# A change to a kernel

A Trainium2 kernel in raw Bass. Each change is traced through the code before it is run; then its result is given, and at the end why.

## The inputs

The reference program's inputs, by name, type and shape:

~~~text
x: float32 [16, 64, 256]
ctx_2048: float32 [16, 1601, 256]
itok_BxS_0_1023: int32 [16, 64]
L0_xattn_W_kvc: float32 [256, 64]
L0_xattn_W_dq: float32 [256, 96]
L0_xattn_W_uq: float32 [96, 2048]
L0_xattn_W_qr: float32 [96, 1024]
L0_xattn_W_uk: float32 [64, 2048]
L0_xattn_W_kr: float32 [64, 64]
L0_xattn_W_uv: float32 [64, 2048]
L0_xattn_W_o: float32 [2048, 256]
L0_attn_Wq: float32 [256, 256]
L0_attn_Wk: float32 [256, 256]
L0_attn_Wv: float32 [256, 256]
L0_attn_Wo: float32 [256, 256]
L0_ffn_w_router: float32 [8, 256]
L0_ffn_wg: float32 [8, 640, 256]
L0_ffn_wu: float32 [8, 640, 256]
L0_ffn_wd: float32 [8, 256, 640]
L0_ffn_sg: float32 [2, 640, 256]
L0_ffn_su: float32 [2, 640, 256]
L0_ffn_sd: float32 [2, 256, 640]
~~~

## The kernel

This version passes the check below. Parts that the changes do not touch are left out, as marked.

~~~python
from contextlib import ExitStack
import numpy as np
import concourse.bass as bass
from concourse import mybir
F32 = mybir.dt.float32
BF16 = mybir.dt.bfloat16
I32 = mybir.dt.int32
U32 = mybir.dt.uint32
ALU = mybir.AluOpType
ACT = mybir.ActivationFunctionType
AX = mybir.AxisListType
P = 128
B, LQ, D = 16, 64, 256
LK = 1601
T = B * LQ
NT = T // P
KT = D // P
TB = P // LQ
H, HD, KVC, QC, R = 16, 128, 64, 96, 64
NP_ = H // 2
LOOKBACK = 8
NEG = -1e30
XSCALE = float(1.0 / np.sqrt(np.float32(HD + R)))
EPS = 1e-5
DH = D // H
SSCALE = 1.0 / LQ ** 0.5
E, TOPK, I, NSH = 8, 2, 640, 2
IC = I // P
CA = 3 * P
WX = KT * 2 * I + IC * D
NU = (T * TOPK + E * (P - 1)) // P
# ... lines 32 to 38 stand in the diff
HEAD = {"reload": 32, "stats": 3, "power": 1, "norm": 1, "xT": 1, "xT_out": 1, "qc": 1, "qc_out": 1,
        "y": 1, "y_out": 1, "rotate": 2, "qT": 1, "qT_out": 1}
CHUNK = {"ctx": 64, "window": 4, "kv": 1, "kv_out": 1, "krotate": 2, "kT": 1, "kT_out": 1}
for _b in range(TB):
    CHUNK |= {f"scores{_b}": 1, f"max{_b}": 4, f"exp{_b}": 1, f"pT{_b}": 1, f"pT_out{_b}": 1,
              f"values{_b}": 1, f"sum{_b}": 2}
# ... lines 45 to 50 stand in the diff
def build(nc, dram):
    with ExitStack() as ctx:
        def sb(name, shape, dt=F32):
            return ctx.enter_context(nc.sbuf_tensor(name, shape, dt))
# ... lines 55 to 72 stand in the diff
            at = [0]
            def cut(*shape):
                n = int(np.prod(shape))
                part = store[:, at[0]:at[0] + n]
                at[0] += n
                letters = "abcd"[:len(shape)]
                return part.rearrange(f"p ({' '.join(letters)}) -> p {' '.join(letters)}",
                                      **dict(zip(letters[1:], shape[1:])))
            return cut
        cut = carve(w_shared[:].rearrange("p e n -> p (e n)"))
        w_uq, w_uk, w_uv, w_o = cut(H, QC), cut(H, KVC), cut(H, KVC), cut(H, D)
# ... lines 84 to 92 stand in the diff
        a_wv = cut_b(KT, D)
        a_wo = cut_b(2, D)
        x_sb = sb("x_sb", [P, NT, D])
        bn = sb("bn", [P, 6])
        mv1 = sb("mv1", [P, 2])
        eps = sb("eps", [P, 2])
        xr = sb("xr", [P, D])
        mv = sb("mv", [P, NT, 2])
        rstd = sb("rstd", [P, NT])
        xn = sb("xn", [P, D])
        xnT = sb("xnT", [P, KT, P])
        qcT = sb("qcT", [QC, P])
        ctxT = cut_b(TB, KT, P)
# ... lines 106 to 123 left out
        pr = cut_b(NP_, TB, LQ)
        srec = sb("srec", [P, NP_, TB])
        On = ctxT[:, 0].rearrange("p k t -> p (k t)").rearrange("p (b n c) -> p b n c", b=TB, n=NP_)
        OT = ctxT[:, 1].rearrange("p h (b q) -> p h b q", b=TB)
        seg_row_i = Pb[0:1, 0].rearrange("p n k -> p (n k)").bitcast(I32)
        seg_row = Pb[0:1, 1].rearrange("p n k -> p (n k)")
        far = sb("far", [1, 4])
        far_i = sb("far_i", [1, 1], I32)
        top_s = sb("top_s", [P, TB, NP_])
        new_s = sb("new_s", [P, TB, NP_])
        fade = sb("fade", [P, TB, NP_])
        g_mv = sb("g_mv", [P, 2])
        g_rstd = sb("g_rstd", [P, 1])
# ... lines 137 to 149 stand in the diff
        score = sb("score", [P, NT, E])
        rest = sb("rest", [P, NT, E])
        pref = sb("pref", [P, NT, E])
        pick = sb("pick", [P, TOPK, NT, E])
# ... lines 154 to 169 left out
        zeros = sil[:, 0:NU * D // ZC]
        dist = xT_all[:, :, 0, :]
        acc = xn3[:].rearrange("p n d -> p (n d)")[:, 0:TB * NP_ * (KVC + 1)].rearrange(
            "p (b n c) -> p b n c", b=TB, n=NP_)
        gdist = xT_all[:, 0, 0, :]
        prT = xn3[:].rearrange("p n d -> p (n d)")[:, 0:NP_ * P].rearrange("p (n t) -> p n t", n=NP_)
        hid = sb("hid", [P, I])
        kT = hid[:, 0:KT * P].rearrange("p (k t) -> p k t", k=KT)
# ... lines 178 to 180 left out
        names = """tiles_sent row_in far_ready g_step moe_in zero_set zeroed ws_in wr_in late_in c_xn3 c_xT_ps c_xT lg_ps lg e_done
            picked_done rank_ps slots_done scattered xs_in uxT_ps uxT ga_ps gb_ps sil_a sil_b hid_a hid_b
            hT_ps hT_a hT_b y_ps y_done y_out out_ready""".split()
        (tiles_sent, row_in, far_ready, g_step, moe_in, zero_set, zeroed, ws_in, wr_in, late_in, c_xn3, c_xT_ps, c_xT, lg_ps, lg, e_done,
# ... lines 185 to 191 stand in the diff
            s_ps sub_done p_done pt_ps pt_done u_ps un_done ut_ps ut_done proj_ps x2_done ones_set
# ... lines 193 to 199 stand in the diff
         s_ps, sub_done, p_done, pt_ps, pt_done, u_ps, un_done, ut_ps, ut_done, proj_ps, x2_done, ones_set,
         bxn, bT_ps, bxT_done, bq_ps, bqm, bkv_ps, bk_done, bv_done, bs_ps, bs_used, bmax, bsub, bp_done, bpt_ps,
         bpt_done, bo_ps, bon, bot_done, bproj_ps, x3_done, out_done) = [S[n] for n in names]
        block = ctx.enter_context(nc.Block())
        OC = TB * (2 * DH + 1)
        def bank(b, n=1, cols=512):
            return ps[:, b, 0:cols] if n == 1 else ps[:, b:b + n, 0:cols]
        class Stage:
            def __init__(self, eng, part, name, tile, chunk=0):
                base = {"HEAD": 0, "CHUNK": HEAD_STEPS, "TAIL": HEAD_STEPS + CHUNKS * CHUNK_STEPS}[part]
                self.table = {"HEAD": HEAD, "CHUNK": CHUNK, "TAIL": TAIL}[part]
                self.eng, self.steps = eng, self.table[name]
                self.base = tile * TILE_STEPS + chunk * CHUNK_STEPS + (base + before_stage(self.table, name))
                self.done = 0
                if not isinstance(self.base, int) or self.base > 0:
                    eng.wait_ge(g_step, self.base)
            def step(self, ins):
                self.done += 1
                ins.then_inc(g_step, 1)
                self.eng.wait_ge(g_step, self.base + self.done)
# ... lines 220 to 222 left out
        def chunks(eng, do):
            with eng.Fori(0, CHUNKS - 1) as c:
                do(c, False)
            do(CHUNKS - 1, True)
        def general(eng, tile):
            eng.wait_ge(far_ready, 1)
# ... lines 229 to 235 stand in the diff
        def after(eng, s, count):
            if not isinstance(count, int) or count > 0:
# ... lines 238 to 262 stand in the diff
            slots_flat = dram["x_slots"].rearrange("(p r) d -> p (r d)", p=P)
            n = NU * D // ZC
            for c in range(ZC):
                sp.dma_start(slots_flat[:, c * n:(c + 1) * n], zeros).then_inc(zeroed, 16)
            sp.wait_ge(absorb_m, 1)
            sp.dma_start(w_shared[:], dram["w_shared"]).then_inc(ws_in, 16)
            for e in range(E // 4):
                sp.dma_start(w_routed[:, e, :], dram["w_routed"][e]).then_inc(wr_in, 16)
            def g_tile(i):
                x = dram["x"].rearrange("(n p) d -> n p d", p=P)[i]
                sp.dma_start(xr[:], x).then_inc(g_step, 16)
                sp.dma_start(x_sb[:, i, :], x).then_inc(g_step, 16)
                def g_chunk(c, last):
                    Stage(sp, "CHUNK", "ctx", i, c)
                    rows = slice(LAST, LK) if last else bass.ds(c * P, P)
# ... lines 278 to 280 left out
                    sp.dma_start(gtab[:, 0, :], dram["rope_c_all"][rows, :]).then_inc(g_step, 16)
                    sp.dma_start(gtab[:, 1, :], dram["rope_s_all"][rows, :]).then_inc(g_step, 16)
                chunks(sp, g_chunk)
                sp.wait_ge(g_step, i * TILE_STEPS + TILE_STEPS)
                sp.sem_inc(tiles_sent, 1)
            general(sp, g_tile)
            sp.wait_ge(x2_done, NT)
            sp.wait_ge(win_ready, 1)
            for e in range(E // 2, E):
                sp.dma_start(w_routed[:, e, :], dram["w_routed"][e]).then_inc(late_in, 16)
            sp.wait_ge(x3_done, NT)
            for e in range(E // 4, E // 2):
                sp.dma_start(w_routed[:, e, :], dram["w_routed"][e]).then_inc(late_in, 16)
            def load_slots(u):
                after(sp, uxT_ps, u)
                sp.dma_start(xs[:], x_slots[u]).then_inc(xs_in, 16)
            def store_slots(u):
                sp.wait_ge(y_done, NA + u + 1)
                sp.dma_start(y_slots[u], y_sb[:]).then_inc(y_out, 16)
            x_slots = dram["x_slots"].rearrange("(u p) d -> u p d", p=P)
            y_slots = dram["y_slots"].rearrange("(u p) d -> u p d", p=P)
            sp.wait_ge(scattered, 16 * TOPK * NT)
# ... lines 303 to 309 left out
            for i in range(NT):
                sp.wait_ge(out_ready, i + 1)
                sp.dma_start(dram["out"].rearrange("(n p) d -> n p d", p=P)[i], x_sb[:, i, :]).then_inc(out_done, 16)
            sp.wait_ge(out_done, 16 * NT)
        @block.gpsimd
        def _(pool):
            steps = [0]
            def link(ins):
                steps[0] += 1
                ins.then_inc(pool_step, 1)
                pool.wait_ge(pool_step, steps[0])
            pool.memset(zeros, 0.0).then_inc(zero_set, 1)
            pool.memset(half[:], -0.5).then_inc(ones_set, 1)
            pool.memset(eps[:, 0:1], 0.0).then_inc(ones_set, 1)
            pool.memset(eps[:, 1:2], EPS).then_inc(ones_set, 1)
            pool.memset(kv_ext[:], 1.0).then_inc(ones_set, 1)
            pool.memset(v_ext, 0.0).then_inc(ones_set, 1)
            pool.wait_ge(ones_set, 5)
            for b in range(TB):
                pool.memset(v_ext[b * LQ:(b + 1) * LQ, :, :, b, 2 * DH:], 1.0).then_inc(ones_set, 1)
            pool.wait_ge(ones_set, 7)
# ... lines 331 to 340 stand in the diff
                    stage.end(pool.tensor_tensor(g_rstd[:], g_mv[:, 1:2], half[:, 0:1], ALU.pow))
            general(pool, g_tile)
            def b_subtract(i):
                pool.wait_ge(bmax, i + 1)
                s = sc.rearrange("p n b k -> p (n b) k")
                pool.tensor_tensor(s, s, smx[:].unsqueeze(2).to_broadcast([P, NP_ * TB, LQ]), ALU.subtract).then_inc(bsub, 1)
# ... lines 347 to 353 stand in the diff
            pool.wait_ge(zeroed, 16 * ZC)
            for k in range(TOPK):
                for i in range(NT):
                    pool.indirect_dma_start(dram["x_slots"], bass.IndirectOffsetOnAxis(ap=slot_i[:, k, i:i + 1], axis=0),
                                            xn3[:, i, :], None).then_inc(scattered, 16)
            pool.wait_ge(y_out, 16 * NU)
            pool.wait_ge(scattered, 16 * TOPK * NT)
            for i in range(NT):
                if i >= NA:
                    pool.wait_ge(uxT, NU + i + 1)
                for k in range(TOPK):
                    pool.indirect_dma_start(got[k][:, i, :], None, dram["y_slots"],
                                            bass.IndirectOffsetOnAxis(ap=slot_i[:, k, i:i + 1], axis=0)).then_inc(gathered[i], 16)
        @block.vector
        def _(dve):
            steps = [0, 0]
            def link(ins, base=0):
                steps[0] += 1
                ins.then_inc(dve_step, 1)
                dve.wait_ge(dve_step, base + steps[0])
            def join(i, link_, b, done):
                link_(dve.tensor_tensor(xr[:], x_sb[:, i, :], ps[:, b, 0:D], ALU.add))
                link_(dve.bn_stats(bn[:], xr[:]))
# ... lines 377 to 389 stand in the diff
            lo, hi = slice(0, hr), slice(hr, R)
            def normed(i, count, dst, used_sem, signal, used):
                dve.wait_ge(rstd_ready, count)
                after(dve, used_sem, used)
                dve.tensor_scalar(dst[:], x_sb[:, i, :], mv[:, i, 0:1], rstd[:, bass.ds(i, 1)],
                                  ALU.subtract, ALU.mult).then_inc(signal, 1)
            def rotate_k(tc, nc_, ts, ns):
                dve.tensor_tensor(Ktok[:, :, KVC:], kr_raw[:], tables(tc, nc_, TB), ALU.mult)
                dve.tensor_tensor(kr_t[:, :, lo], kr_raw[:, :, hi], tables(ts, ns, TB, lo), ALU.mult)
                return dve.tensor_tensor(kr_t[:, :, hi], kr_raw[:, :, lo], tables(ts, ns, TB, hi), ALU.mult)
            def rotate_q():
                y = ps[:, 2:4, :].rearrange("p b (h r) -> p (b h) r", r=R)
                dve.tensor_tensor(Qtok[:, :, KVC:], y, tables(rope_c, 0, H), ALU.mult)
# ... lines 403 to 408 left out
            def front_k(i, link_):
                dve.wait_ge(kv_raw, i + 1)
                after(dve, kT_ps, i)
                link_(rotate_k(rope_c, 1, rope_s, 1))
                dve.tensor_tensor(Ktok[:, :, KVC:], Ktok[:, :, KVC:], kr_t[:], ALU.add).then_inc(krope, 1)
            def front_q(i):
                dve.wait_ge(yrope_ps, i + 1)
                after(dve, qt_hi_ps, i)
                rotate_q().then_inc(yrope_used, 1)
                dve.wait_ge(yrope_used, i + 1)
                dve.tensor_tensor(Qtok[:, :, KVC:], Qtok[:, :, KVC:], qr_t, ALU.add).then_inc(qrope, 1)
            def front_qt(i):
                dve.wait_ge(qt_lo_ps, i + 1)
                dve.tensor_copy(QT[:, :, 0:8, :].rearrange("p b h q -> p h b q"),
                                ps[:, 0:2, :].rearrange("p n (h b q) -> p (n h) b q", b=TB, q=LQ)).then_inc(qt_lo, 1)
            def softmax_in(i, b, link_):
# ... lines 425 to 429 left out
                dve.tensor_tensor(Pb[:, b], s, nmx[:, b, :].unsqueeze(2).to_broadcast([P, NP_, P]),
# ... lines 431 to 437 left out
                                  ALU.mult).then_inc(un_done, 1)
            def residual(i, link_):
                dve.wait_ge(proj_ps, i + 1)
# ... lines 441 to 447 stand in the diff
                softmax_in(i, 1, link_)
                if ahead:
                    front_k(i + 1, link_)
                values_out(i, 0, link_)
                if ahead:
                    front_q(i + 1)
                values_out(i, 1, link_)
# ... lines 455 to 467 stand in the diff
            link(dve.tensor_reduce(far[:, 1:2], seg_row, AX.X, ALU.min))
# ... lines 469 to 477 stand in the diff
            with dve.Fori(1, NT - 1) as i:
                n = [0]
                def in_loop(ins):
                    n[0] += 1
                    ins.then_inc(dve_step, 1)
                    dve.wait_ge(dve_step, (i - 1) * K + (base + n[0]))
# ... lines 484 to 488 left out
            def g_tile(i):
                stage = Stage(dve, "HEAD", "stats", i)
# ... lines 491 to 501 left out
                def g_chunk(c, last):
# ... lines 503 to 514 left out
                    for b in range(TB):
# ... lines 516 to 527 left out
                        stage.end(dve.tensor_tensor(a, a, u, ALU.add))
# ... lines 529 to 531 left out
                stage.end(dve.tensor_tensor(Un, acc[:, :, :, 0:KVC], rec[:].unsqueeze(3).to_broadcast([P, TB, NP_, KVC]),
                                            ALU.mult))
                stage = Stage(dve, "TAIL", "join", i)
                stage.step(dve.tensor_tensor(xr[:], x_sb[:, i, :], ps[:, 7, 0:D], ALU.add))
                stage.step(dve.bn_stats(bn[:], xr[:]))
                dve.tensor_tensor(x_sb[:, i, :], x_sb[:, i, :], ps[:, 7, 0:D], ALU.add)
                stage.step(dve.bn_aggr(mv1[:], bn[:]))
                stage.end(dve.tensor_tensor(g_mv[:], mv1[:], eps[:], ALU.add))
                stage = Stage(dve, "TAIL", "keep", i)
# ... lines 541 to 546 stand in the diff
                for j in range(4):
                    last = dve.tensor_scalar(qm[:, :, :, j, :], q, hmask[:, j:j + 1], None, ALU.mult)
                last.then_inc(bqm, 1)
            def b_maximum(i):
                dve.wait_ge(bs_ps, i + 1)
                after(dve, bp_done, i)
                s = ps[:, 0:2, :].rearrange("p r (a k) -> p (r a) k", k=LQ)
                f = sc.rearrange("p n b k -> p (n b) k")
                dve.tensor_tensor(f, s, tril[:].unsqueeze(1).to_broadcast([P, NP_ * TB, LQ]), ALU.mult).then_inc(bs_used, 1)
                dve.wait_ge(bs_used, i + 1)
                dve.tensor_reduce(smx[:], f, AX.X, ALU.max).then_inc(bmax, 1)
            def values_of(rows):
                return ps[rows, 6:8, 0:NP_ // 2 * OC].rearrange("p g (n b c) -> p g n b c", n=NP_ // 2, b=TB)
            def b_divide(i, link_):
                dve.wait_ge(bo_ps, i + 1)
                link_(dve.reciprocal(srec[:].rearrange("p (g n) b -> p g n b", g=2), values_of(slice(0, P))[:, :, :, :, 2 * DH]))
                for h in range(2):
                    q = slice(LQ * h, LQ * h + LQ)
                    for b in range(TB):
                        o = values_of(q)[:, :, :, b, DH * h:DH * h + DH]
                        last = dve.tensor_tensor(On[q, b].rearrange("p (g n) c -> p g n c", g=2), o,
                                                 srec[q, :, b].rearrange("p (g n) -> p g n", g=2).unsqueeze(3).to_broadcast(
                                                     [LQ, 2, NP_ // 2, DH]), ALU.mult)
                last.then_inc(bon, 1)
            def b_residual(i, link_):
                dve.wait_ge(bproj_ps, i + 1)
# ... lines 573 to 579 stand in the diff
                    b_maximum(i + 1)
# ... lines 581 to 588 stand in the diff
            b_body(0, link, True, True, False)
            b_body(1, link, True, True, False)
            base = steps[0]
            K = 4
            with dve.Fori(2, NT - 2) as i:
                n = [0]
                def in_loop(ins):
                    n[0] += 1
                    ins.then_inc(dve_step, 1)
                    dve.wait_ge(dve_step, (i - 2) * K + (base + n[0]))
                b_body(i, in_loop, True, True, True)
                assert n[0] == K, n[0]
            steps[0] = base + K * (NT - 4)
            b_body(NT - 2, link, False, True, True)
            b_body(NT - 1, link, False, False, True)
            b_residual(NT - 2, link)
# ... lines 605 to 615 stand in the diff
            dve.tensor_scalar(logit[:].rearrange("p n e -> p (n e)"), ps[:, 4, 0:NT * E], -1.0, 87.0,
                              ALU.mult, ALU.min).then_inc(lg, 1)
            every = [P, NT, E]
            def over(t):
# ... lines 620 to 626 stand in the diff
            src = score
            for k in range(TOPK):
                link(dve.tensor_reduce(top[:, k, :], src[:], AX.X, ALU.max))
                link(dve.tensor_tensor(pref[:], src[:], over(top[:, k, :]), ALU.is_equal))
                link(dve.tensor_tensor(pref[:], pref[:], along(rank[:]), ALU.mult))
                link(dve.tensor_reduce(first[:], pref[:], AX.X, ALU.max))
                link(dve.tensor_tensor(pick[:, k], pref[:], over(first[:]), ALU.is_equal))
                if k == 0:
                    link(dve.scalar_tensor_tensor(rest[:], pick[:, 0], -2.0, score[:], ALU.mult, ALU.add))
                    src = rest
            link(dve.tensor_tensor(picked[:], pick[:, 0], pick[:, 1], ALU.add))
            dve.tensor_reduce(mine[:], picked[:].rearrange("p n e -> p e n"), AX.X, ALU.add).then_inc(picked_done, 1)
            link(dve.tensor_tensor(total[:], top[:, 0, :], top[:, 1, :], ALU.add))
# ... lines 640 to 670 left out
            def shared_out(i, routed):
                dve.wait_ge(y_ps, i + (routed + 1))
                dve.tensor_tensor(x_sb[:, i, :], x_sb[:, i, :], ps[:, 6, 0:D], ALU.add).then_inc(y_done, 1)
# ... lines 674 to 708 left out
            with dve.Fori(NA, NT - 2) as i:
                shared_tile(i, NU)
            for i in range(NA - 1):
                combine(i)
            shared_tile(NT - 2, NU)
            for i in range(NA - 1, NT - 2):
                combine(i)
            n = NT * NSH + NU - 2
# ... lines 717 to 719 left out
            unit_T(n + 1)
            shared_out(NT - 1, NU)
            dve.wait_ge(y_done, NT + NU)
# ... lines 723 to 732 stand in the diff
            act.copy(w_k[:, :, KVC:], ps[:, 0, 0:KT * R].rearrange("p (k r) -> p k r", r=R)).then_inc(absorb_k, 1)
            act.wait_ge(absorb_q_ps, 1)
            act.copy(w_q[:, 0].rearrange("p h c -> p (h c)"), ps[0:QC, 2:4, :].rearrange("p b n -> p (b n)")).then_inc(absorb_q, 1)
            def lat_at():
                return ps[:, 0:2, :].rearrange("p b (h c) -> p (b h) c", c=KVC)
            def qT_at(b):
                return ps[:, b:b + 2, :].rearrange("p n (h b q) -> p (n h) b q", b=TB, q=LQ)
            def kv_at():
                return ps[:, 2, 0:TB * (KVC + R)].rearrange("p (b c) -> p b c", b=TB)
            def kT_at():
                return ps[:, 2, 0:TB * P].rearrange("p (b t) -> p b t", t=P)
            def uT_at(b):
                return ps[:, 4 + 2 * b, :].rearrange("p (j h q) -> p j h q", j=NP_ // 2, h=2)
            def xT_out(i):
                act.wait_ge(xT_ps, i + 1)
                act.copy(xnT[:], ps[:, 0, 0:D].rearrange("p (k t) -> p k t", t=P)).then_inc(xT_done, 1)
            def qc_kv_out(i):
                act.wait_ge(qc_ps, i + 1)
                act.copy(qcT[:], ps[0:QC, 1, 0:P]).then_inc(qc_done, 1)
# ... lines 752 to 773 left out
            def pt_out(i, b):
                act.wait_ge(pt_ps, TB * i + b + 1)
                act.copy(PT[:, b], two(4 + 2 * b)).then_inc(pt_done, 1)
            def ut_out(i, b):
                act.wait_ge(ut_ps, TB * i + b + 1)
                act.copy(UT[:, :, :, b * LQ:(b + 1) * LQ], uT_at(b)).then_inc(ut_done, 1)
# ... lines 780 to 835 left out
            def b_xT_out(i):
                act.wait_ge(bT_ps, i + 1)
                act.copy(xnT[:], ps[:, 2, 0:D].rearrange("p (k t) -> p k t", t=P)).then_inc(bxT_done, 1)
            def b_OT_out(i):
                act.wait_ge(bT_ps, i + 4)
                act.copy(OT.rearrange("p h b q -> p b h q"),
                         ps[:, 2, D:2 * D].rearrange("p (b h q) -> p b h q", b=TB, h=2)).then_inc(bot_done, 1)
            def b_k_out(i):
                act.wait_ge(bkv_ps, i + 1)
                act.copy(kT, ps[:, 3, 0:KT * P].rearrange("p (k t) -> p k t", t=P)).then_inc(bk_done, 1)
            def b_v_out(i, parity):
                after(act, bo_ps, i - 1)
                for b in range(TB):
                    rows = slice(b * LQ, (b + 1) * LQ)
# ... lines 850 to 855 left out
            def b_step(i, parity, ahead, next_, behind):
# ... lines 857 to 861 left out
                act.copy(prT, two(4)).then_inc(bpt_done, 1)
# ... lines 863 to 942 left out
        def _(pe):
            def transpose(out, src):
                return pe.transpose(out, src, ident[:])
# ... lines 946 to 975 left out
            def scores_work(b, half_, window):
                at = ps[:, 4 + 2 * b + half_, :]
# ... lines 978 to 1003 left out
            def xT(i):
                pe.wait_ge(xn_ready, i + 1)
                after(pe, qt_lo, i)
                xT_work().then_inc(xT_ps, 1)
# ... lines 1008 to 1010 left out
            def kv(i):
                pe.wait_ge(ctx_in, (i + 1) * (16 * TB))
# ... lines 1013 to 1044 left out
            def values(i, b):
                pe.wait_ge(pt_done, TB * i + b + 1)
                pe.wait_ge(kvx, i + 1)
                values_work(b).then_inc(u_ps, 1)
# ... lines 1049 to 1054 left out
            def body(i, ahead, behind):
# ... lines 1056 to 1072 left out
                values(i, 1)
                if ahead:
                    k_T(i + 1)
                    q_T(i + 1, 0, qt_lo_ps)
                values_T(i, 1)
                if ahead:
# ... lines 1079 to 1086 stand in the diff
            for h in range(H):
                last = pe.matmul(ps[0:QC, 2 + h // 8, (h % 8) * KVC:(h % 8 + 1) * KVC], w_uq[:, h, :], w_uk[:, h, :],
                                 start=True, stop=True)
# ... lines 1090 to 1092 left out
            qc(0)
            pe.wait_ge(absorb_q, 1)
            kv(0)
# ... lines 1096 to 1102 stand in the diff
                    for p in range(2):
                        head = 4 * j + 2 * p + h
                        last = pe.matmul(ps[KVC * p:KVC * (p + 1), 4 + n // 2, (n % 2) * D:(n % 2 + 1) * D],
                                         w_uv[:, head, :], w_o[:, head, :], start=True, stop=True)
# ... lines 1107 to 1111 left out
            pe.wait_ge(win_ready, 1)
# ... lines 1113 to 1146 left out
            def b_transposes(x, o):
# ... lines 1148 to 1151 left out
                if x is not None:
                    pe.wait_ge(bxn, x + 1)
# ... lines 1154 to 1156 left out
                last.then_inc(bT_ps, 1)
            def b_qkv(i):
# ... lines 1159 to 1166 left out
                tall(a_wq, 2).then_inc(bq_ps, 1)
# ... lines 1168 to 1173 left out
            def b_scores(i):
# ... lines 1175 to 1177 left out
                for r in range(2):
                    rows = slice(64 * r, 64 * r + 64)
# ... lines 1180 to 1203 left out
            def b_project(i):
                pe.wait_ge(bot_done, i + 1)
                for h in range(2):
                    last = pe.matmul(ps[:, 5, 0:D], OT[:, h], a_wo[:, h, :], start=h == 0, stop=h == 1)
                last.then_inc(bproj_ps, 1)
            def b_step(i, parity, ahead, next_, behind):
# ... lines 1210 to 1212 left out
                b_probs_T(i)
                if ahead:
                    b_qkv(i + 2)
# ... lines 1216 to 1222 stand in the diff
            b_scores(0)
            b_qkv(1)
            b_step(0, 0, True, True, False)
# ... lines 1226 to 1235 left out
            for g in range(NT // 2):
                pe.wait_ge(c_xn3, 2 * g + 2)
                for i in (2 * g, 2 * g + 1):
                    for k in range(KT):
# ... lines 1240 to 1246 stand in the diff
                    for k in range(KT):
                        last = pe.matmul(ps[:, 4, i * E:(i + 1) * E], xT_all[:, i, k, :], w_router[:, k, :],
                                         start=k == 0, stop=k == KT - 1)
            last.then_inc(lg_ps, 1)
            def ranks():
                pe.wait_ge(picked_done, 1)
                flat = picked[:].rearrange("p n e -> p (n e)")
                pe.matmul(ps[:, 7, 0:NT * E], before[:], flat, start=True, stop=False)
                for ago in range(1, NT):
                    pe.matmul(ps[:, 7, ago * E:NT * E], ones[:], flat[:, 0:(NT - ago) * E], start=False, stop=ago == NT - 1)
                pe.matmul(ps[:, 7, NT * E:(NT + 1) * E], ones[:], mine[:], start=True, stop=True).then_inc(rank_ps, 1)
            def gate_up(w, signal, lo, hi, banks):
# ... lines 1259 to 1351 left out
            pe.wait_ge(uxT, NA + NU + 1)
# ... lines 1353 to 1355 left out
            pe.wait_ge(y_done, NA + NU - 1)
# ... lines 1357 to 1363 left out
def rope_tables():
    half = R // 2
    inv = (np.float32(1.0) / np.float32(10000.0) ** (np.arange(half, dtype=np.float32) / np.float32(half))).astype(np.float32)
    ang = np.arange(LK, dtype=np.float32)[:, None] * inv
    c, s = np.cos(ang), np.sin(ang)
    return np.concatenate([c, c], 1).astype(np.float32), np.concatenate([-s, s], 1).astype(np.float32)
def constants():
    cos, sin = rope_tables()
    part = np.arange(P)
    pos = part % LQ
    two = lambda t: np.stack([t[pos], t[:P]], 1)
    sel = np.zeros((P, TB, P), np.float32)
    for b in range(TB):
# ... lines 1377 to 1391 stand in the diff
    }
def laid_out(inputs):
    a = {k: np.asarray(v) for k, v in inputs.items()}
    g = lambda n: a["L0_xattn_" + n]
    s = lambda n: a["L0_attn_" + n]
    rows = lambda w: w.reshape(KT, P, -1).transpose(1, 0, 2)
    heads = lambda w, n: w.reshape(n, H, HD).transpose(2, 1, 0)
    def expert(gate, up, down):
        n = gate.shape[0]
# ... lines 1401 to 1427 stand in the diff
    for name in ("x_slots", "y_slots"):
        dram[name] = nc.dram_tensor(name, (NU * P, D), F32, kind="Internal").ap()
    dram["out"] = nc.dram_tensor("out_0_dram", (T, D), F32, kind="ExternalOutput").ap()
    build(nc, dram)
    r = run_bass_kernel_spmd(nc, [arrays], core_ids=[0])
    return r.results[0]["out_0_dram"].reshape(B, LQ, D)
~~~

## The check

Each version is built for the chip and then run in the instruction-level simulator with its race detector on. The run must end, and the outputs must be finite and agree with the reference within bounds. A version can fail by a data race, a semaphore race, a deadlock, NaN or inf, wrong values, a read of memory that it has not written, or a refusal by the build. The simulator fills memory that was never written with NaN and refuses most reads of bytes that still belong to an earlier tile. The race detector takes semaphore waits and drains, with what follows from them, as order. Queue order serves between TensorE's matmuls and transposes, except in the row-tile case below; on another engine it does not order a compute instruction's write after an earlier compute instruction's read, whatever the distance. It also counts as data races, when nothing orders them, two engines on one PSUM bank and 32-partition quadrant, reads included; two matmuls from different row tiles of one tiling mode into one bank and quadrant; and two Pool instructions in which different Q7 cores both read or both write the same 16 partitions, the cores being counted from each operand's start partition. A wait on an engine's compute instruction covers its earlier compute instructions. Most reads of SBUF or PSUM bytes last written under another tensor's name are refused, padding included.

## Change 1, to the kernel above

~~~diff
--- before.py
+++ after.py
@@ -32,7 +32,7 @@
 ZC = 16
 NA = NT // 2
 UA = NA * NSH
-WARM_UP = 26
+WARM_UP = 12
 CHUNKS = -(-LK // P)
 LAST = LK - P
 SEEN = (CHUNKS - 1) * P - LAST
@@ -45,6 +45,9 @@
 TAIL = {"divide": 2, "uT": 1, "uT_out": 1, "project": 1, "join": 4, "power2": 1, "keep": 1}
 HEAD_STEPS, CHUNK_STEPS, TAIL_STEPS = (sum(x.values()) for x in (HEAD, CHUNK, TAIL))
 TILE_STEPS = HEAD_STEPS + CHUNKS * CHUNK_STEPS + TAIL_STEPS
+PACK_A = {"ident": P, "rope_c": 2 * R, "rope_s": 2 * R, "sel": TB * P // 2, "keypos": P}
+PACK_B = {"tril": LQ, "hmask": 4, "w_router": KT * E, "ones": P, "before": P, "rank": E, "upto": E * E, "steps_of": E,
+          "unit_no": NU}
 def before_stage(part, name):
     keys = list(part)
     return sum(part[k] for k in keys[:keys.index(name)])
@@ -55,18 +58,22 @@
         def sem(name):
             return ctx.enter_context(nc.semaphore(name))
         ps = ctx.enter_context(nc.psum_tensor("ps", [P, 8, 512], F32))
-        ident = sb("ident", [P, P])
-        rope_c = sb("rope_c", [P, 2, R])
-        rope_s = sb("rope_s", [P, 2, R])
-        sel = sb("sel", [P, TB, P], BF16)
-        tril = sb("tril", [P, LQ])
-        hmask = sb("hmask", [P, 4])
-        keypos = sb("keypos", [P, P])
+        consts_a = sb("consts_a", [P, sum(PACK_A.values())])
+        consts_b = sb("consts_b", [P, sum(PACK_B.values())])
+        def packed(store, table, name):
+            at = before_stage(table, name)
+            return store[:, at:at + table[name]]
+        ident = packed(consts_a, PACK_A, "ident")
+        rope_c = packed(consts_a, PACK_A, "rope_c").rearrange("p (n r) -> p n r", n=2)
+        rope_s = packed(consts_a, PACK_A, "rope_s").rearrange("p (n r) -> p n r", n=2)
+        sel = packed(consts_a, PACK_A, "sel").bitcast(BF16).rearrange("p (b t) -> p b t", b=TB)
+        keypos = packed(consts_a, PACK_A, "keypos")
+        seg_i = sb("seg_i", [P, NT], I32)
+        tril = packed(consts_b, PACK_B, "tril")
+        hmask = packed(consts_b, PACK_B, "hmask")
         half = sb("half", [P, NT])
-        seg_i = sb("seg_i", [P, NT], I32)
         seg = sb("seg", [P, NT])
         win = sb("win", [P, NT, P], BF16)
-        w_dq = sb("w_dq", [P, KT, QC])
         w_shared = sb("w_shared", [P, NSH, WX])
         w_routed = sb("w_routed", [P, E, WX])
         def carve(store):
@@ -84,9 +91,10 @@
         cut = carve(w_routed[:, E // 2:, :].rearrange("p e n -> p (e n)"))
         w_q = cut(2, H, KVC)[0:QC]
         cut_b = carve(w_routed[:, E // 4:E // 2, :].rearrange("p e n -> p (e n)"))
-        w_kvcT = sb("w_kvcT", [KVC, D])
-        w_kr = sb("w_kr", [KVC, R])
-        w_k = sb("w_k", [P, KT, KVC + R])
+        w_kT = sb("w_kT", [KVC, D + R])
+        w_kvcT, w_kr = w_kT[:, 0:D], w_kT[:, D:]
+        w_kd = sb("w_kd", [P, KT, KVC + R + QC])
+        w_k, w_dq = w_kd[:, :, 0:KVC + R], w_kd[:, :, KVC + R:]
         w_m = cut(NP_, D)
         a_wq = cut_b(KT, D)
         a_wk = cut_b(KT, D)
@@ -137,13 +145,13 @@
         segc = sb("segc", [P, 1])
         gwin = sb("gwin", [P, P], BF16)
         gtab = sb("gtab", [P, 2, R])
-        w_router = sb("w_router", [P, KT, E])
-        ones = sb("ones", [P, P])
-        before = sb("before", [P, P])
-        rank = sb("rank", [P, E])
-        upto = sb("upto", [P, E, E])
-        steps_of = sb("steps_of", [P, E])
-        unit_no = sb("unit_no", [P, NU])
+        w_router = packed(consts_b, PACK_B, "w_router").rearrange("p (k e) -> p k e", k=KT)
+        ones = packed(consts_b, PACK_B, "ones")
+        before = packed(consts_b, PACK_B, "before")
+        rank = packed(consts_b, PACK_B, "rank")
+        upto = packed(consts_b, PACK_B, "upto").rearrange("p (e f) -> p e f", e=E)
+        steps_of = packed(consts_b, PACK_B, "steps_of")
+        unit_no = packed(consts_b, PACK_B, "unit_no")
         xn3 = sb("xn3", [P, NT, D])
         xT_all = sb("xT_all", [P, NT, KT, P])
         logit = sb("logit", [P, NT, E])
@@ -185,7 +193,7 @@
          picked_done, rank_ps, slots_done, scattered, xs_in, uxT_ps, uxT, ga_ps, gb_ps, sil_a, sil_b, hid_a, hid_b,
          hT_ps, hT_a, hT_b, y_ps, y_done, y_out, out_ready) = [sem(n) for n in names]
         gathered = [sem(f"gathered{i}") for i in range(NT)]
-        names = """const_in x_in wk_in wv_in wo_in aw_in ctx_in win_ready dve_step pool_step
+        names = """const_in x0_in x_in wk_in wv_in wo_in aw_in ctx_in win_ready dve_step pool_step
             absorb_q_ps absorb_q absorb_k_ps absorb_k absorb_m_ps absorb_m
             mv_ready rstd_ready xn_ready xT_ps xT_done qc_ps qc_done kv_ps kv_raw ylat_ps qlat
             yrope_ps yrope_used qrope krope kT_ps kT_done qt_lo_ps qt_lo qt_hi_ps qt_hi kvx
@@ -193,7 +201,7 @@
             bxn bT_ps bxT_done bq_ps bqm bkv_ps bk_done bv_done bs_ps bs_used bmax bsub bp_done bpt_ps
             bpt_done bo_ps bon bot_done bproj_ps x3_done out_done""".split()
         S = {n: sem(n) for n in names}
-        (const_in, x_in, wk_in, wv_in, wo_in, aw_in, ctx_in, win_ready, dve_step, pool_step,
+        (const_in, x0_in, x_in, wk_in, wv_in, wo_in, aw_in, ctx_in, win_ready, dve_step, pool_step,
          absorb_q_ps, absorb_q, absorb_k_ps, absorb_k, absorb_m_ps, absorb_m,
          mv_ready, rstd_ready, xn_ready, xT_ps, xT_done, qc_ps, qc_done, kv_ps, kv_raw, ylat_ps, qlat,
          yrope_ps, yrope_used, qrope, krope, kT_ps, kT_done, qt_lo_ps, qt_lo, qt_hi_ps, qt_hi, kvx,
@@ -229,7 +237,7 @@
             flag = eng.value_load(far_i[0:1, 0:1], min_val=0, max_val=2)
             with eng.If(flag > 0):
                 eng.wait_ge(x2_done, NT)
-                eng.wait_ge(rstd_ready, NT + 1)
+                eng.wait_ge(rstd_ready, NT + 2)
                 with eng.Fori(0, NT) as i:
                     tile(i)
                 eng.wait_ge(g_step, NT * TILE_STEPS)
@@ -238,25 +246,20 @@
                 eng.wait_ge(s, count)
         @block.sync
         def _(sp):
-            for dst, src in ((w_uq[:], dram["w_uq"]), (w_uk[:], dram["w_uk"]),
-                             (w_kvcT[:], dram["w_kvcT"]), (w_kr[:], dram["w_kr"]),
-                             (w_k[:, :, 0:KVC], dram["w_kvc"]), (w_dq[:], dram["w_dq"]),
-                             (w_q[:, 1], dram["w_qr"])):
-                sp.dma_start(dst, src).then_inc(wk_in, 16)
+            sp.dma_start(w_shared[:].rearrange("p e n -> p (e n)")[:, 0:H * (QC + KVC)], dram["w_uqk"]).then_inc(wk_in, 16)
+            sp.dma_start(w_kT[:], dram["w_kT"]).then_inc(wk_in, 16)
+            sp.dma_start(w_kd[:], dram["w_kd"]).then_inc(wk_in, 16)
+            sp.dma_start(w_q[:, 1], dram["w_qr"]).then_inc(wk_in, 16)
             def load_ctx(i):
                 after(sp, kv_ps, i)
                 for b in range(TB):
                     sp.dma_start(ctxT[:, b], dram["ctxT"][TB * i + b].rearrange(
                         "(k p) n -> p k n", p=P)[:, :, 0:P]).then_inc(ctx_in, 16)
             load_ctx(0)
-            sp.dma_start(w_uv[:], dram["w_uv"]).then_inc(wv_in, 16)
-            sp.dma_start(w_o[:], dram["w_o"]).then_inc(wo_in, 16)
-            sp.dma_start(seg_row_i, dram["seg_row"]).then_inc(row_in, 16)
-            for dst, src in ((w_router, "w_router"), (ones, "ones"), (before, "before"), (rank, "rank"),
-                             (upto, "upto"), (steps_of, "steps_of"), (unit_no, "unit_no")):
-                sp.dma_start(dst[:], dram[src]).then_inc(moe_in, 16)
-            for dst, src in ((a_wq, "a_wq"), (a_wk, "a_wk"), (a_wv, "a_wv"), (a_wo, "a_wo")):
-                sp.dma_start(dst[:], dram[src]).then_inc(aw_in, 16)
+            sp.dma_start(w_shared[:].rearrange("p e n -> p (e n)")[:, H * (QC + KVC):H * (QC + 2 * KVC + D)], dram["w_uvo"]
+                         ).then_inc(wv_in, 16)
+            sp.dma_start(consts_b[:], dram["consts_b"]).then_inc(moe_in, 16)
+            sp.dma_start(w_routed[:, E // 4, 0:4 * KT * D], dram["a_w"]).then_inc(aw_in, 16)
             with sp.Fori(1, NT) as i:
                 load_ctx(i)
             sp.wait_ge(zero_set, 1)
@@ -331,10 +334,11 @@
             def rstd_of(i, count):
                 pool.wait_ge(mv_ready, count)
                 pool.tensor_tensor(rstd[:, bass.ds(i, 1)], mv[:, i, 1:2], half[:, 0:1], ALU.pow).then_inc(rstd_ready, 1)
-            pool.wait_ge(mv_ready, 1)
-            pool.tensor_tensor(rstd[:], mv[:, :, 1], half[:], ALU.pow).then_inc(rstd_ready, 1)
+            rstd_of(0, 1)
+            pool.wait_ge(mv_ready, 2)
+            pool.tensor_tensor(rstd[:, 1:], mv[:, 1:, 1], half[:, 1:], ALU.pow).then_inc(rstd_ready, 1)
             with pool.Fori(0, NT) as i:
-                rstd_of(i, i + 2)
+                rstd_of(i, i + 3)
             def g_tile(i):
                 for part, name in (("HEAD", "power"), ("TAIL", "power2")):
                     stage = Stage(pool, part, name, i)
@@ -347,7 +351,7 @@
             with pool.Fori(0, NT) as i:
                 b_subtract(i)
             for lo, hi in ((0, NT - 2), (NT - 2, NT)):
-                pool.wait_ge(mv_ready, NT + 1 + hi)
+                pool.wait_ge(mv_ready, NT + 2 + hi)
                 pool.tensor_tensor(rstd[:, lo:hi], mv[:, lo:hi, 1], half[:, lo:hi], ALU.pow).then_inc(rstd_ready, 1)
             pool.wait_ge(slots_done, 1)
             pool.wait_ge(c_xn3, NT)
@@ -377,13 +381,13 @@
                 dve.tensor_tensor(x_sb[:, i, :], x_sb[:, i, :], ps[:, b, 0:D], ALU.add).then_inc(done, 1)
                 link_(dve.bn_aggr(mv1[:], bn[:]))
                 dve.tensor_tensor(mv[:, i, :], mv1[:], eps[:], ALU.add).then_inc(mv_ready, 1)
-            dve.wait_ge(x_in, 16)
-            dve.wait_ge(ones_set, 7)
-            for i in range(NT):
+            def stats(i):
                 link(dve.bn_stats(bn[:], x_sb[:, i, :]))
                 link(dve.bn_aggr(mv1[:], bn[:]))
-                last = dve.tensor_tensor(mv[:, i, :], mv1[:], eps[:], ALU.add)
-            last.then_inc(mv_ready, 1)
+                return dve.tensor_tensor(mv[:, i, :], mv1[:], eps[:], ALU.add)
+            dve.wait_ge(x0_in, 16)
+            dve.wait_ge(ones_set, 7)
+            stats(0).then_inc(mv_ready, 1)
             def tables(t, which, n, part=slice(0, R)):
                 return t[:, which, part].unsqueeze(1).to_broadcast([P, n, part.stop - part.start])
             hr = R // 2
@@ -441,7 +445,7 @@
                 join(i, link_, 7, x2_done)
             def body(i, link_, ahead, behind):
                 if ahead:
-                    normed(i + 1, 1, xn, xT_ps, xn_ready, i + 1)
+                    normed(i + 1, 2, xn, xT_ps, xn_ready, i + 1)
                 softmax_in(i, 0, link_)
                 if behind:
                     residual(i - 1, link_)
@@ -455,13 +459,20 @@
                 if ahead:
                     front_qt(i + 1)
             normed(0, 1, xn, xT_ps, xn_ready, 0)
-            dve.wait_ge(const_in, 16 * 8)
+            dve.wait_ge(const_in, 16 * 2)
             link(dve.tensor_copy(seg[:], seg_i[:]))
             link(dve.tensor_scalar(seg[:], seg[:], -LOOKBACK / 2, None, ALU.add))
             link(dve.tensor_tensor(dist, keypos[:].unsqueeze(1).to_broadcast([P, NT, P]),
                                    seg[:].unsqueeze(2).to_broadcast([P, NT, P]), ALU.subtract))
             link(dve.tensor_tensor(dist, dist, dist, ALU.mult))
             dve.tensor_scalar(win[:], dist, (LOOKBACK / 2) ** 2, NEG, ALU.is_gt, ALU.mult).then_inc(win_ready, 1)
+            dve.wait_ge(x_in, 16)
+            for i in range(1, NT):
+                last = stats(i)
+            last.then_inc(mv_ready, 1)
+            front_k(0, link)
+            front_q(0)
+            front_qt(0)
             dve.wait_ge(row_in, 16)
             link(dve.tensor_copy(seg_row, seg_row_i))
             link(dve.tensor_reduce(far[:, 0:1], seg_row, AX.X, ALU.max))
@@ -469,9 +480,6 @@
             link(dve.tensor_scalar(far[:, 2:3], far[:, 0:1], float(P - 1), None, ALU.is_gt))
             link(dve.tensor_scalar(far[:, 3:4], far[:, 1:2], 0.0, None, ALU.is_lt))
             dve.tensor_tensor(far_i[:], far[:, 2:3], far[:, 3:4], ALU.add).then_inc(far_ready, 1)
-            front_k(0, link)
-            front_q(0)
-            front_qt(0)
             body(0, link, True, False)
             base = steps[0]
             K = 8
@@ -541,6 +549,7 @@
                 dve.tensor_scalar(mv[:, i, :], g_mv[:], 0.0, None, ALU.add)
                 stage.end(dve.tensor_scalar(rstd[:, bass.ds(i, 1)], g_rstd[:], 0.0, None, ALU.add))
             general(dve, g_tile)
+            dve.wait_ge(moe_in, 16)
             def b_queries(i):
                 dve.wait_ge(bq_ps, i + 1)
                 q = ps[:, 2, 0:KT * P].rearrange("p (k b q) -> p k b q", k=KT, b=TB)
@@ -573,7 +582,7 @@
                 join(i, link_, 5, x3_done)
             def b_body(i, link_, ahead, next_, behind):
                 if ahead:
-                    normed(i + 2, NT + 1, xn, bT_ps, bxn, i + 2)
+                    normed(i + 2, NT + 2, xn, bT_ps, bxn, i + 2)
                 if behind:
                     b_residual(i - 2, link_)
                 if next_:
@@ -581,8 +590,8 @@
                 if ahead:
                     b_queries(i + 2)
                 b_divide(i, link_)
-            normed(0, NT + 1, xn, bT_ps, bxn, 0)
-            normed(1, NT + 1, xn, bT_ps, bxn, 1)
+            normed(0, NT + 2, xn, bT_ps, bxn, 0)
+            normed(1, NT + 2, xn, bT_ps, bxn, 1)
             b_queries(0)
             b_maximum(0)
             b_queries(1)
@@ -605,11 +614,11 @@
             def c_norm(i):
                 dve.tensor_scalar(xn3[:, i, :], x_sb[:, i, :], mv[:, i, 0:1], rstd[:, i:i + 1],
                                   ALU.subtract, ALU.mult).then_inc(c_xn3, 1)
-            dve.wait_ge(rstd_ready, NT + 2)
+            dve.wait_ge(rstd_ready, NT + 3)
             for i in range(NT - 2):
                 c_norm(i)
             b_residual(NT - 1, link)
-            dve.wait_ge(rstd_ready, NT + 3)
+            dve.wait_ge(rstd_ready, NT + 4)
             for i in range(NT - 2, NT):
                 c_norm(i)
             dve.wait_ge(lg_ps, 1)
@@ -620,7 +629,7 @@
                 return t.unsqueeze(2).to_broadcast(every)
             def along(t):
                 return t.unsqueeze(1).to_broadcast(every)
-            dve.wait_ge(moe_in, 16 * 7)
+            dve.wait_ge(moe_in, 16)
             dve.wait_ge(e_done, 1)
             link(dve.tensor_scalar(score[:], score[:], 1.0, None, ALU.add))
             link(dve.reciprocal(score[:], score[:]))
@@ -723,10 +732,12 @@
             combine(NT - 1)
         @block.scalar
         def _(act):
-            act.dma_start(x_sb[:], dram["x"].rearrange("(n p) d -> p n d", p=P)).then_inc(x_in, 16)
-            for dst, src in ((ident, "ident"), (rope_c, "rope_c"), (rope_s, "rope_s"), (sel, "sel"), (seg_i, "seg"),
-                             (keypos, "keypos"), (tril, "tril"), (hmask, "hmask")):
-                act.dma_start(dst[:], dram[src]).then_inc(const_in, 16)
+            x_tiles = dram["x"].rearrange("(n p) d -> p n d", p=P)
+            act.dma_start(x_sb[:, 0:1, :], x_tiles[:, 0:1, :]).then_inc(x0_in, 16)
+            act.dma_start(consts_a[:], dram["consts_a"]).then_inc(const_in, 16)
+            act.dma_start(seg_i[:], dram["seg"]).then_inc(const_in, 16)
+            act.dma_start(x_sb[:, 1:, :], x_tiles[:, 1:, :]).then_inc(x_in, 16)
+            act.dma_start(seg_row_i, dram["seg_row"]).then_inc(row_in, 16)
             def two(b):
                 return ps[:, b:b + 2, :].rearrange("p b (h t) -> p (b h) t", t=P)
             act.wait_ge(absorb_k_ps, 1)
@@ -1079,8 +1090,8 @@
                     q_T(i + 1, 1, qt_hi_ps)
             pe.wait_ge(zero_set, 1)
             keep_warm(WARM_UP)
-            pe.wait_ge(wk_in, 16 * 7)
-            pe.wait_ge(const_in, 16 * 8)
+            pe.wait_ge(wk_in, 16 * 4)
+            pe.wait_ge(const_in, 16 * 2)
             for k in range(KT):
                 last = pe.matmul(ps[:, 0, k * R:(k + 1) * R], w_kvcT[:, k * P:(k + 1) * P], w_kr[:], start=True, stop=True)
             last.then_inc(absorb_k_ps, 1)
@@ -1096,7 +1107,6 @@
             y_lat(0)
             y_rope(0)
             pe.wait_ge(wv_in, 16)
-            pe.wait_ge(wo_in, 16)
             for j in range(NP_ // 2):
                 for h in range(2):
                     n = 2 * j + h
@@ -1216,7 +1226,7 @@
                 b_values(i, parity)
                 if behind:
                     b_project(i - 1)
-            pe.wait_ge(aw_in, 16 * 4)
+            pe.wait_ge(aw_in, 16)
             b_transposes(0, None)
             b_qkv(0)
             b_transposes(1, None)
@@ -1240,7 +1250,7 @@
                         c = ((i % 2) * KT + k) * P
                         last = transpose(ps[:, g, c:c + P], xn3[:, i, k * P:(k + 1) * P])
                 last.then_inc(c_xT_ps, 1)
-            pe.wait_ge(moe_in, 16 * 7)
+            pe.wait_ge(moe_in, 16)
             for g in range(NT // 2):
                 pe.wait_ge(c_xT, g + 1)
                 for i in (2 * g, 2 * g + 1):
@@ -1377,15 +1387,15 @@
         sel[:, b, :] = (part[:, None] // LQ == b) & (part[:, None] % LQ == part[None, :] % LQ)
     return {
         "ident": np.eye(P, dtype=np.float32),
-        "rope_c": two(cos), "rope_s": two(sin),
+        "rope_c": two(cos).reshape(P, 2 * R), "rope_s": two(sin).reshape(P, 2 * R),
         "rope_c_all": cos, "rope_s_all": sin,
-        "sel": sel.astype(mybir.dt.np(BF16)),
+        "sel": np.ascontiguousarray(sel.astype(mybir.dt.np(BF16)).reshape(P, TB * P)).view(np.float32),
         "keypos": np.broadcast_to(np.arange(P, dtype=np.float32), (P, P)),
         "tril": (np.arange(LQ)[None, :] <= pos[:, None]).astype(np.float32),
         "ones": np.ones((P, P), np.float32),
         "before": (part[:, None] < part[None, :]).astype(np.float32),
         "rank": np.broadcast_to(E - np.arange(E, dtype=np.float32), (P, E)),
-        "upto": np.broadcast_to(np.tril(np.ones((E, E), np.float32)), (P, E, E)),
+        "upto": np.broadcast_to(np.tril(np.ones((E, E), np.float32)).reshape(E * E), (P, E * E)),
         "steps_of": np.broadcast_to(P * np.arange(E, dtype=np.float32), (P, E)),
         "unit_no": np.broadcast_to(np.arange(NU, dtype=np.float32), (P, NU)),
         "hmask": np.stack([(part // DH) % 4 == j for j in range(4)], 1).astype(np.float32),
@@ -1401,27 +1411,33 @@
         gu = np.stack([gate, up], 1).transpose(0, 3, 1, 2).reshape(n, KT, P, 2 * I).transpose(0, 2, 1, 3)
         dn = down.transpose(0, 2, 1).reshape(n, IC, P, D).transpose(0, 2, 1, 3)
         return np.concatenate([gu.reshape(n, P, -1), dn.reshape(n, P, -1)], 2)
+    flat = lambda w: np.ascontiguousarray(w).reshape(w.shape[0], -1)
+    c = constants()
+    c["w_router"] = flat(rows(a["L0_ffn_w_router"].T))
+    pack = lambda table: np.concatenate([c[n] for n in table], 1)
+    a_wo = s("Wo").reshape(NP_, 2, DH, D).transpose(0, 2, 1, 3).reshape(P, 2, D)
     return {
         "x": a["x"].reshape(T, D),
         "ctxT": a["ctx_2048"].transpose(0, 2, 1),
         "seg": a["itok_BxS_0_1023"].reshape(NT, P).T,
         "seg_row": a["itok_BxS_0_1023"].reshape(1, T),
-        "w_uq": heads(g("W_uq"), QC), "w_uk": heads(g("W_uk"), KVC), "w_uv": heads(g("W_uv"), KVC),
-        "w_kvcT": g("W_kvc").T, "w_kr": g("W_kr"), "w_kvc": rows(g("W_kvc")),
-        "w_dq": rows(g("W_dq")), "w_qr": g("W_qr").reshape(QC, H, R),
-        "w_o": g("W_o").reshape(H, HD, D).transpose(1, 0, 2),
-        "a_wq": rows(s("Wq")), "a_wk": rows(s("Wk")), "a_wv": rows(s("Wv")),
-        "w_router": rows(a["L0_ffn_w_router"].T),
+        "consts_a": pack(PACK_A), "consts_b": pack(PACK_B),
+        "rope_c_all": c["rope_c_all"], "rope_s_all": c["rope_s_all"],
+        "w_uqk": np.concatenate([flat(heads(g("W_uq"), QC)), flat(heads(g("W_uk"), KVC))], 1),
+        "w_uvo": np.concatenate([flat(heads(g("W_uv"), KVC)), flat(g("W_o").reshape(H, HD, D).transpose(1, 0, 2))], 1),
+        "w_kT": np.concatenate([g("W_kvc").T, g("W_kr")], 1),
+        "w_kd": np.concatenate([rows(g("W_kvc")), np.zeros((P, KT, R), np.float32), rows(g("W_dq"))], 2),
+        "w_qr": g("W_qr").reshape(QC, H, R),
+        "a_w": np.concatenate([flat(rows(s("Wq"))), flat(rows(s("Wk"))), flat(rows(s("Wv"))), flat(a_wo)], 1),
         "w_routed": expert(*(a["L0_ffn_" + n] for n in ("wg", "wu", "wd"))),
         "w_shared": expert(*(a["L0_ffn_" + n] for n in ("sg", "su", "sd"))).transpose(1, 0, 2),
-        "a_wo": s("Wo").reshape(NP_, 2, DH, D).transpose(0, 2, 1, 3).reshape(P, 2, D),
     }
 def kernel(**inputs):
     import concourse.bacc as bacc
     from concourse.bass_utils import run_bass_kernel_spmd
     nc = bacc.Bacc("TRN2", target_bir_lowering=False, num_devices=1)
     arrays, dram = {}, {}
-    for name, a in {**laid_out(inputs), **constants()}.items():
+    for name, a in laid_out(inputs).items():
         a = np.ascontiguousarray(a)
         arrays["in_" + name] = a
         dram[name] = nc.dram_tensor("in_" + name, a.shape, mybir.dt.from_np(a.dtype), kind="ExternalInput").ap()
~~~

### Trace

1. The hunks, in order.
- WARM_UP goes from 26 to 12. PACK_A and PACK_B tables are added.
- ident, rope_c, rope_s, sel, keypos become views of consts_a; tril, hmask, w_router, ones, before, rank, upto, steps_of, unit_no become views of consts_b. seg_i stays a tensor.
- w_kvcT and w_kr share w_kT; w_k and w_dq share w_kd.
- Semaphore x0_in is added.
- The `general` guard waits `rstd_ready` NT + 2.
- SP: four wk_in DMAs, one wv_in, one moe_in, one aw_in; the seg_row load leaves SP.
- Pool: rstd is computed for tile 0, then for tiles 1 to 7; later counts rise by one.
- DVE: `stats(i)` is split; tiles 1..7 and front_k/q/qt(0) come before the far computation; a moe_in wait stands before the b phase; rstd counts rise by one.
- ACT: x tile 0, consts_a, seg, the rest of x, seg_row.
- PE: wait counts change and the wo_in wait is removed.
- Host: packing of the arrays.

2. Packed weights in w_shared. The cuts are w_uq H*QC = 1536, w_uk 1024, w_uv 1024, w_o 4096 elements. The first DMA covers 0:2560 and the second 2560 to 16*(96+128+256) = 7680. WX = 2*2*640 + 5*256 = 3840, so NSH*WX = 7680 and the end fits exactly. On the host `heads` gives [128, 16, n], and `flat` keeps h-major then n, matching cut(H, n). w_o is flattened as [HD, H, D]. The layouts agree.

3. The a_w DMA. `cut_b` starts at w_routed[:, 2, 0], and its first four cuts are a_wq, a_wk, a_wv, a_wo, each 512 elements. The target `w_routed[:, E // 4, 0:4 * KT * D]` is 2048 elements starting there, inside the 3840 of that row. ctxT begins at 2048, untouched. a_wo on the host is [P, 2, D]. Closed.

4. w_kd. Host columns are KVC = 64, R = 64 zeros, QC = 96, total 224 = KVC+R+QC. ACT writes `w_k[:, :, KVC:]`; w_k is a slice 128 wide, so the write covers 64..127 and spares w_dq. Could the DMA's zeros land after that write? ACT waits `absorb_k_ps`, which PE raises after `wk_in, 16 * 4`: all four transfers at full count. The Trainium skill's DMA page says only the full increment means landed, and 64 is the total of the four. No overwrite is possible.

5. w_kT is [64, 256 + 64]; w_kvcT columns 0:256 and w_kr columns 256:320. The host concatenates the same order.

6. consts_a: 128 + 128 + 128 + 128 + 128 = 640 columns. sel has TB*P//2 = 128 fp32 words, that is 256 bf16, rearranged to 2 x 128. The host views the [P, 256] bf16 array as [P, 128] float32, so the bytes are kept. Its start, word 384, is aligned. Patterns such as 0x3F803F80 are finite, so no NaN enters. rope tables are [P, 2, R] flattened to 128. consts_b: tril 64, hmask 4, w_router 16, 128, 128, 8, 64, 8, NU = 3064 // 128 = 23. Each host array has the stated width; w_router is added to `c` before `pack` runs.

7. Who reads the constants before they land? PE reads ident after `const_in, 16 * 2`. DVE reads keypos, seg_i and the rope tables after the same wait. tril and hmask were under const_in and now come through moe_in. Their printed readers are b_queries and b_maximum, both on DVE after the added `dve.wait_ge(moe_in, 16)`. w_router, ones and before on PE come after `moe_in, 16`; `ranks` follows that wait. Closed.

8. x. `stats(0)` follows `x0_in`; normed(0) uses tile 0 only. Tiles 1..7 are read after `x_in`. Body 0's normed(1) comes later on DVE.

9. mv_ready and rstd_ready by hand. stats(0) gives mv_ready 1, Pool writes rstd[:, 0], rstd_ready 1. stats(7) gives 2, Pool writes rstd[:, 1:], rstd_ready 2. Join 0 gives mv_ready 3, and `rstd_of(i, i + 3)` with i = 0 waits 3; i = 4 waits 7; i = 7 waits 10 = NT + 2. rstd_ready ends at 10, the value normed in the b phase and the guard await. B joins give mv_ready 10 + k; Pool waits 10 + 6 and 10 + 8, then rstd_ready reaches 11 and 12, matching NT + 3 and NT + 4. No count is off.

10. Does Pool's read of mv race with a join? Join 0 overwrites mv[:, 0] after DVE waited rstd_ready 1 in normed(0). Join 1 overwrites mv[:, 1] after normed(1) waited 2. stats(1..7) write other columns than the one rstd_of(0, 1) reads. Ordered.

11. bn and mv1 on DVE. The tensor_tensor of stats(0) reads mv1 unlinked; the next mv1 write is bn_aggr in stats(1), after several linked instructions whose waits cover it. bn is rewritten only after a linked bn_aggr. Each following stats works the same way. The last mv1 read is covered by the link in front_k(0).

12. Moved front_k/q/qt(0). They wait for kv_raw, yrope_ps and qt_lo_ps, produced by ACT and PE from xn_ready and contexts; none of those printed producers needs far_ready, whose waits sit in `general`. win_ready is raised before them. PE's path to kv(0) and the transposes does not need seg_row. No cycle shows.

13. Pb as seg_row storage. ACT loads seg_row into Pb[0:1, 0]; DVE reads it after `row_in, 16`, now after front_q(0). Could front_q write the same bytes? It writes Qtok and qr_t. qr_t has no `[:]`, so it is some view, and its definition stands in left-out lines. If it overlapped Pb, the moved order would matter; nothing printed says so. softmax_in(0, 0), which writes Pb[:, 0], still comes after the linked reduces.

14. The link total before body(0) is only reordered, and `base = steps[0]` is taken afterwards; K = 8 per loop trip is unaffected since body adds no link.

15. The removed wo_in wait: w_o is now part of the wv_in transfer, and `pe.wait_ge(wv_in, 16)` remains. The reload of w_shared still waits absorb_m. The unused semaphore is harmless. Fewer warm-up matmuls remove no wait.

16. Weighing: every packed range, count and wait checked closes. The riskiest new access is DVE's late read of seg_row_i in Pb, ordered by `dve.wait_ge(row_in, 16)` and dependent on the hidden place of qr_t; the next is the tril and hmask read, closed by `dve.wait_ge(moe_in, 16)`. A pass is expected.

Verdict before the run: it passes the check (chance of passing: 82 in 100).

### Result

The version passed the check. It also gave the right result on a Trainium2 chip.

## Why change 1 passed

A near version failed with a semaphore race:

~~~text
SemaphoreRace: DVE (I-464) waits for semaphore $145 x_in >= 16, which can be met by Activation (I-1481) (incremented it to 16) and also by Activation (I-1483) (incremented it to 32): on hardware the wait may pass after either.
~~~

From that version to this one (the hunks that bear on the fault; 6 others are left out):

~~~diff
--- before.py
+++ after.py
@@ -194,5 +194,5 @@
          hT_ps, hT_a, hT_b, y_ps, y_done, y_out, out_ready) = [sem(n) for n in names]
         gathered = [sem(f"gathered{i}") for i in range(NT)]
-        names = """const_in x_in wk_in wv_in wo_in aw_in ctx_in win_ready dve_step pool_step
+        names = """const_in x0_in x_in wk_in wv_in wo_in aw_in ctx_in win_ready dve_step pool_step
             absorb_q_ps absorb_q absorb_k_ps absorb_k absorb_m_ps absorb_m
             mv_ready rstd_ready xn_ready xT_ps xT_done qc_ps qc_done kv_ps kv_raw ylat_ps qlat
@@ -202,5 +202,5 @@
             bpt_done bo_ps bon bot_done bproj_ps x3_done out_done""".split()
         S = {n: sem(n) for n in names}
-        (const_in, x_in, wk_in, wv_in, wo_in, aw_in, ctx_in, win_ready, dve_step, pool_step,
+        (const_in, x0_in, x_in, wk_in, wv_in, wo_in, aw_in, ctx_in, win_ready, dve_step, pool_step,
          absorb_q_ps, absorb_q, absorb_k_ps, absorb_k, absorb_m_ps, absorb_m,
          mv_ready, rstd_ready, xn_ready, xT_ps, xT_done, qc_ps, qc_done, kv_ps, kv_raw, ylat_ps, qlat,
@@ -386,5 +386,5 @@
                 link(dve.bn_aggr(mv1[:], bn[:]))
                 return dve.tensor_tensor(mv[:, i, :], mv1[:], eps[:], ALU.add)
-            dve.wait_ge(x_in, 16)
+            dve.wait_ge(x0_in, 16)
             dve.wait_ge(ones_set, 7)
             stats(0).then_inc(mv_ready, 1)
@@ -467,5 +467,5 @@
             link(dve.tensor_tensor(dist, dist, dist, ALU.mult))
             dve.tensor_scalar(win[:], dist, (LOOKBACK / 2) ** 2, NEG, ALU.is_gt, ALU.mult).then_inc(win_ready, 1)
-            dve.wait_ge(x_in, 16 * 2)
+            dve.wait_ge(x_in, 16)
             for i in range(1, NT):
                 last = stats(i)
@@ -734,6 +734,7 @@
         def _(act):
             x_tiles = dram["x"].rearrange("(n p) d -> p n d", p=P)
-            act.dma_start(x_sb[:, 0:1, :], x_tiles[:, 0:1, :]).then_inc(x_in, 16)
+            act.dma_start(x_sb[:, 0:1, :], x_tiles[:, 0:1, :]).then_inc(x0_in, 16)
             act.dma_start(consts_a[:], dram["consts_a"]).then_inc(const_in, 16)
+            act.dma_start(seg_i[:], dram["seg"]).then_inc(const_in, 16)
             act.dma_start(x_sb[:, 1:, :], x_tiles[:, 1:, :]).then_inc(x_in, 16)
             act.dma_start(seg_row_i, dram["seg_row"]).then_inc(row_in, 16)
~~~

The easiest place to break was the split load of x. ACT issues tile 0, `consts_a`, `seg` and tiles 1 to 7 with no wait between them, so several DMAs are in flight together. DVE needs tile 0 alone before `stats(0)`.

Here tile 0 increments `x0_in` and the remainder increments `x_in`. Each semaphore has one DMA and one threshold, 16, so `dve.wait_ge(x0_in, 16)` can be met only by tile 0.

The near version put both loads on `x_in` and waited for 16, then 32. Its message names that first wait: `x_in >= 16` could be met by I-1481 or by I-1483. The hunks that add `x0_in` remove this. The added `seg_i` load, which increments `const_in`, does not bear on it.

The rule comes from the message and also from the Trainium skill's DMA page: a DMA's 16 increments come from engines that finish independently, so two DMAs in flight on one semaphore can mix their counts below the total.

The other semaphores that the changed opening loads share are awaited at their totals: `wk_in` at 64 for four DMAs, `const_in` at 32 for two. `ctx_in` is awaited tile by tile, but `load_ctx(i)` first waits on `kv_ps`, raised after the previous tile's loads.

The trace in hindsight. Step 8 decided it, but only partly: it matched `stats(0)` to `x0_in` and tiles 1 to 7 to `x_in`, without saying why one shared semaphore would fail. Step 4 applied the full-total rule to `wk_in` alone. Recounted: 2560 + 5120 = 7680 elements, 640 columns in `consts_a`, and `rstd_ready` ends at 8 + 4 = 12. Step 13 rested on the left-out definition of `qr_t`, and step 12 on partly left-out PE and ACT code; the pass settles for the check that neither hid a fault.

To carry over. When one load is split so that an engine can start on its first part, check that no wait stands at a partial count of a semaphore shared by DMAs in flight together: the first part needs its own semaphore, or the wait must be for the total, or the later part's increment must be ordered after the wait or after the first part's increment.
